# A change to a kernel

A Trainium2 kernel in raw Bass. Each change is traced through the code before it is run; then its result is given, and at the end why.

## The inputs

From the reference program:

~~~python
kernel_name = 'mk_gnn_preln_d1_gnn_r8_6d8190'
_drawn_inputs = setup_inputs
def setup_inputs(seed: int=0):
    np.random.seed(seed)
    _w = jnp.asarray
    def _rec_inputs():
        import jax
        import jax.numpy as jnp
        _gk = jax.random.key(seed)
        x = -0.0006008 + 1.001 * jax.random.normal(jax.random.fold_in(_gk, 1), (6250, 256), jnp.float32)
        _s = jax.random.randint(jax.random.fold_in(_gk, 2), (50000,), 0, 6250, jnp.int32)
        _d = jax.random.randint(jax.random.fold_in(_gk, 3), (50000,), 0, 6250, jnp.int32)
        _loop = jnp.arange(6250, dtype=jnp.int32)
        src = jnp.concatenate([_s, _d, _loop])
        dst = jnp.concatenate([_d, _s, _loop])
        _o = jnp.argsort(dst, stable=True)
        src = src[_o]
        dst = dst[_o]
        edge_attr_256 = -0.000128692 + 0.999872 * jax.random.normal(jax.random.fold_in(_gk, 12), (106250, 256), jnp.float32)
        return (x, src, dst, edge_attr_256)
    x, src, dst, edge_attr_256 = _rec_inputs()
    def _L0_gnn_setup():
        import jax, jax.numpy as jnp
        import numpy as np
        N_NODES = 1250
        N_EDGES = 20000
        D_IN = 256
        D_EDGE = 256
        D_HID = 256
        D_OUT = 256
        key = jax.random.key(seed)
        ks = jax.random.split(key, 12)
        s = 1.0 / np.sqrt(D_IN)
        se = 1.0 / np.sqrt(D_EDGE)
        sh = 1.0 / np.sqrt(D_HID)
        return {'nfeat': jax.random.normal(ks[0], (N_NODES, D_IN), dtype=jnp.float32), 'efeat': jax.random.normal(ks[1], (N_EDGES, D_EDGE), dtype=jnp.float32), 'src': jax.random.randint(ks[2], (N_EDGES,), 0, N_NODES, dtype=jnp.int32), 'dst': jax.random.randint(ks[3], (N_EDGES,), 0, N_NODES, dtype=jnp.int32), 'Wq': jax.random.uniform(ks[4], (D_IN, D_HID), jnp.float32, -s, s), 'bq': jax.random.uniform(ks[5], (D_HID,), jnp.float32, -s, s), 'Wk': jax.random.uniform(ks[6], (D_IN, D_HID), jnp.float32, -s, s), 'bk': jax.random.uniform(ks[7], (D_HID,), jnp.float32, -s, s), 'We': jax.random.uniform(ks[8], (D_EDGE, D_HID), jnp.float32, -se, se), 'be': jax.random.uniform(ks[9], (D_HID,), jnp.float32, -se, se), 'Wr': jax.random.uniform(ks[10], (D_HID, D_OUT), jnp.float32, -sh, sh), 'br': jax.random.uniform(ks[11], (D_OUT,), jnp.float32, -sh, sh)}
    _L0_gnn_all = _L0_gnn_setup()
    _L0_gnn_in = {k: v for k, v in _L0_gnn_all.items() if k in ('Wq', 'bq', 'Wk', 'bk', 'We', 'be', 'Wr', 'br')}
    del _L0_gnn_all
    return {'x': x, 'src': src, 'dst': dst, 'edge_attr_256': edge_attr_256, 'L0_gnn_Wq': _L0_gnn_in['Wq'], 'L0_gnn_bq': _L0_gnn_in['bq'], 'L0_gnn_Wk': _L0_gnn_in['Wk'], 'L0_gnn_bk': _L0_gnn_in['bk'], 'L0_gnn_We': _L0_gnn_in['We'], 'L0_gnn_be': _L0_gnn_in['be'], 'L0_gnn_Wr': _L0_gnn_in['Wr'], 'L0_gnn_br': _L0_gnn_in['br']}
def setup_inputs(seed=0):
    import zlib
    import numpy as np
    out = dict(_drawn_inputs(seed))
    spreads = {}
    factors = {'L0_gnn_br': 6.673}
    for name, (base, spread) in spreads.items():
        noise = np.random.default_rng([zlib.crc32(name.encode()), seed]).standard_normal(out[name].shape)
        drawn = base * np.exp(spread * noise) if base else spread * noise
        out[name] = jnp.asarray(drawn.astype(out[name].dtype))
    for name, factor in factors.items():
        out[name] = (out[name] * factor).astype(out[name].dtype)
    return out
~~~

## The kernel

This version passes the check below. Parts that the changes do not touch are left out, as marked.

~~~python
import numpy as np
import concourse.bass as bass
from concourse import mybir
from contextlib import ExitStack
LANES = 128
NODES = 6250
EDGES = 106250
D = 256
HALVES = D // LANES
BLOCKS = 52
ROWS = BLOCKS * LANES
TILES = 4
GROUP = TILES * LANES
GROUPS = -(-EDGES // GROUP)
UNROLL = 4
BODIES = GROUPS // UNROLL
CHUNKS = 2
GPART = GROUPS // CHUNKS
WIN = 48
PASSES = -(-NODES // WIN)
NO_NODE = -1
EPS = 1e-5
NODE_BLOCKS = 50
NODE_PAIRS = NODE_BLOCKS // 2
FIRST_PAIRS = 2
PAIR_ORDER = tuple(range(FIRST_PAIRS, NODE_PAIRS)) + tuple(range(FIRST_PAIRS))
BLOCK_ORDER = tuple(2 * v + i for v in PAIR_ORDER for i in range(2))
EDGE_PAIRS = TILES // 2
ALL_PAIRS = NODE_PAIRS + EDGE_PAIRS
ALL_BLOCKS = 2 * ALL_PAIRS
NORM_PARTS = ((0, 4), (4, 8), (8, 16), (16, 28), (28, 40), (40, NODE_BLOCKS), (NODE_BLOCKS, ALL_BLOCKS))
NODE_PARTS = len(NORM_PARTS) - 1
FIRST_PAIR = tuple(a // 2 for a, _ in NORM_PARTS)
NRING = 4
FIRST_Q = NRING
Q_BODIES = NODE_BLOCKS - FIRST_Q
Q_SPAN = 2 * LANES - WIN
CLEAR_AHEAD = 2
CLEAR_BODIES = NODE_BLOCKS - CLEAR_AHEAD
BR_LO = 32
STATS_AHEAD = 8
STATS_OF_PAIR = (4, 4) + (3,) * 8 + (4, 3, 3)
POOL_FROM = 5
VECTOR_PAIRS = range(14, 20)
ROOT_STEPS = (None, 1, 3, 7, 13, 16, None)
INVERSE_STEPS = (None, 1, 4, 8, 14, 17, None)
LEAD = 2
WARM_TURNS = 40
WARM_BETWEEN = 8
WARM_LAST = 20
EMPTY_BLOCK = -(-NODES // LANES)
EMPTY_STEP = PAIR_ORDER.index(EMPTY_BLOCK // 2)
STATIC_BODIES = BODIES - 2
KRING = 2 * UNROLL
K_STATIC = STATIC_BODIES - 2
FIRST_IDX = K_STATIC * UNROLL
OUT_LAG = 6
OUT_BODIES = BODIES - OUT_LAG
TAIL = tuple(range(OUT_BODIES, -(-NODES // LANES)))
OUT_SPAN = (OUT_LAG - 2) * LANES
LAST_TILES = -(-EDGES // LANES) - (GROUPS - 1) * TILES
assert 0 < LAST_TILES < TILES and (PASSES - 1) * WIN >= (OUT_BODIES + 1) * LANES
assert Q_SPAN + WIN <= CLEAR_AHEAD * LANES and CLEAR_BODIES <= K_STATIC and K_STATIC % 2 == 0 and Q_BODIES <= K_STATIC and PASSES * WIN <= NODE_BLOCKS * LANES
assert BODIES % 2 == 0 and Q_BODIES % 2 == 0 and BLOCKS == BODIES and (PASSES - 1) * WIN >= OUT_BODIES * LANES and len(TAIL) < NRING
assert NODE_BLOCKS * LANES >= PASSES * WIN and Q_BODIES + 2 < STATIC_BODIES
assert STATS_AHEAD + sum(STATS_OF_PAIR) == NODE_BLOCKS
assert EMPTY_BLOCK == NODE_BLOCKS - 1 and EMPTY_BLOCK % 2 == 1 and EMPTY_STEP < NODE_PAIRS - 1
assert GROUPS % UNROLL == 0 and GROUPS % CHUNKS == 0 and PASSES * WIN <= ROWS
def gnn_program(nc, x, dst_groups, dst_lanes, src_lanes, edges, Wq, bq, Wk, bk, We, be, Wr, br, out):
    F32, F32R = mybir.dt.float32, mybir.dt.float32r
    I32, I16, U32 = mybir.dt.int32, mybir.dt.int16, mybir.dt.uint32
    ALU, ACT, AX = mybir.AluOpType, mybir.ActivationFunctionType, mybir.AxisListType
    k_table = nc.dram_tensor("k_table", (EMPTY_BLOCK * LANES, D), F32, kind="Internal").ap()
    q_table = nc.dram_tensor("q_table", (2, NODE_BLOCKS * LANES, D), F32R, kind="Internal").ap()
    rel_table = nc.dram_tensor("rel_table", (GROUPS, GROUP), I16, kind="Internal").ap()
    x_blocks = x.rearrange("(b p) d -> b p d", p=LANES)
    out_blocks = out.rearrange("(b p) d -> b p d", p=LANES)
    k_blocks = k_table.rearrange("(b p) d -> b p d", p=LANES)
    q_blocks = q_table.rearrange("s (b p) d -> s b p d", p=LANES)
    ctx = ExitStack()
    with ctx:
        def sb(name, shape, dt):
            return ctx.enter_context(nc.sbuf_tensor(name, shape, dt))
        def pb(name, shape):
            return ctx.enter_context(nc.psum_tensor(name, shape, F32))
        def sem(name):
            return ctx.enter_context(nc.semaphore(name))
        ident = sb("ident", [LANES, LANES], F32)
        window_cols = sb("window_cols", [LANES, WIN], I16)
        pass_start = sb("pass_start", [LANES, PASSES], F32)
        lane_wrap = sb("lane_wrap", [2 * WIN, 1], F32)
        nought = sb("nought", [LANES, 1], F32)
        lane_node = sb("lane_node", [2 * WIN, PASSES], F32)
        lane_raw = lane_node
        lane_id = sb("lane_id", [2 * WIN, 1], F32)
        src_idx = sb("src_idx", [LANES, GROUPS, TILES], I32)
        dst_idx = sb("dst_idx", [LANES, GROUPS, TILES], I32)
        rel_idx = dst_idx[:].bitcast(F32)
        rel_g = sb("rel_g", [GPART, CHUNKS, GROUP], I16)
        top_g = sb("top_g", [GPART, CHUNKS], F32)
        low_g = sb("low_g", [GPART, CHUNKS], F32)
        win_g = sb("win_g", [GPART, CHUNKS], F32)
        ranges = sb("ranges", [LANES, 2, GROUPS], F32)
        spans = sb("spans", [LANES, GROUPS], F32)
        span = sb("span", [LANES, 1], F32)
        behind = sb("behind", [LANES, 1], F32)
        before = sb("before", [LANES, 1], F32)
# ... lines 108 to 127 left out
        def norm_of(a, part):
            return a[:, NORM_PARTS[part][0]:NORM_PARTS[part][1]]
        def at(a, k):
            return a[:, k:k + 1]
# ... lines 132 to 134 left out
        ft = sb("ft", [LANES, HALVES, ROWS], F32)
        edge = sb("edge", [LANES, 4, HALVES, GROUP], F32)
        edge_hi = sb("edge_hi", [LANES, 2, HALVES, GROUP], F32R)
        edge_lo = sb("edge_lo", [LANES, 2, HALVES, GROUP], F32R)
        k_rows = sb("k_rows", [LANES, KRING, TILES, D], F32)
        idx = sb("idx", [LANES, 4, TILES], I32)
# ... lines 141 to 146 left out
        m_lo = sb("m_lo", [LANES, 2, TILES * D], F32R)
        x_edge = edge[:, UNROLL - 1].rearrange("p h e -> p (h e)").rearrange("p (t d) -> p t d", d=D)
        x_all = ft[:].rearrange("p h r -> p (h r)").rearrange("p (b d) -> p b d", d=D)
        out_x = pre[:, 0].rearrange("p (s d) -> p s d", d=D)
# ... lines 151 to 162 left out
        def pair_ring(own, more):
            own = own[:].rearrange("p (a b) d -> p a (b d)", a=2)
            more = more.rearrange("p (a n) -> p a n", a=2)
            return (own[:, 0], own[:, 1], more[:, 0], more[:, 1])
# ... lines 167 to 190 left out
        s_wsplit = sem("node_weights_split")
        s_esplit = sem("edge_weights_split")
        s_zero = sem("zeroed")
        s_const = sem("constants_ready")
        s_later = sem("later_constants_ready")
        s_rsplit = sem("output_weights_split")
        s_blank = sem("bias_operands_blank")
        s_x = [sem(f"x_loaded_{c}") for c in range(NODE_PARTS)]
        s_x0 = sem("x_of_first_pair_loaded")
        s_mean0 = sem("means_of_first_pair_ready")
        s_xedge = sem("x_rows_of_first_edges_gathered")
        s_bias = sem("bias_rows_added")
        s_bhi = sem("bias_hi_ready")
        s_blo = sem("bias_lo_ready")
        s_bqrow = sem("bias_rows_in_q_windows")
        s_norm = sem("layernorm_step")
        s_var = sem("variance_ready")
        s_root = sem("deviation_ready")
        s_inv = sem("reciprocal_ready")
        s_mean = sem("means_ready")
        s_rstd = sem("rstd_ready")
        s_shift = sem("shift_ready")
        s_stats = sem("row_statistics_ready")
        s_cleared = sem("ft_blocks_cleared")
        s_unused = sem("unused_columns_cleared")
        s_hn0 = sem("hn_of_first_blocks_ready")
        s_hn1 = sem("hn_of_second_blocks_ready")
        s_hT = sem("h_transposed")
        s_hhi = sem("hT_hi_ready")
        s_hlo = sem("hT_lo_ready")
        s_kp = sem("k_product_done")
        s_qp = sem("q_product_done")
        s_kcopy = sem("k_copied")
        s_qhi = sem("q_hi_ready")
        s_qlo = sem("q_lo_ready")
        s_kstore = [sem(f"k_table_stored_{v}") for v in range(NRING)]
        s_qfirst = [sem(f"first_q_stored_{v}") for v in range(FIRST_PAIRS)]
        s_xq = sem("q_x_loaded")
        s_hq = sem("q_h_ready")
        s_hqT = sem("q_h_transposed")
        s_hqhi = sem("q_hT_hi_ready")
        s_hqlo = sem("q_hT_lo_ready")
        s_qnp = sem("next_q_product_done")
        s_qnhi = sem("next_q_hi_ready")
        s_qnlo = sem("next_q_lo_ready")
        s_qnext = sem("next_q_stored")
        s_edge = [sem(f"edge_loaded_{u}") for u in range(UNROLL)]
        s_row = [sem(f"rel_row_loaded_{u}") for u in range(UNROLL)]
        s_win = [sem(f"q_window_loaded_{u}") for u in range(UNROLL)]
        s_rows = [sem(f"k_rows_gathered_{u}") for u in range(KRING)]
        s_go = sem("gathers_may_start")
        s_wrote = sem("gather_descriptors_written")
        s_go_act = sem("scalar_may_go_on")
        s_idx = sem("idx_ready")
        s_ehi = sem("edge_hi_ready")
        s_elo = sem("edge_lo_ready")
        s_gap = sem("gap_ready")
        s_pick1 = sem("pick_rows_of_bias_set")
        s_pick = sem("pick_ready")
        s_send = sem("send_ready")
        s_prod = sem("edge_product_done")
        s_pre = sem("pre_ready")
        s_mhi = sem("m_hi_ready")
        s_mlo = sem("m_lo_ready")
        s_sum = sem("sum_done")
        s_part = sem("part_ready")
        s_turn = sem("part_transposed")
        s_ft = sem("ft_added")
        s_xo = sem("out_x_loaded")
        s_xtail = sem("tail_x_loaded")
        s_fhi = sem("ft_hi_ready")
        s_flo = sem("ft_lo_ready")
        s_outp = sem("out_product_done")
        s_fin = sem("out_ready")
        s_out = sem("out_stored")
        s_tail = sem("tail_stored")
        s_blank_sums = sem("sum_rows_blank")
        s_nought = sem("nought_ready")
        s_go_sp = sem("sync_may_go_on")
        def after(eng, semaphore, n):
            if isinstance(n, int) and n < 0:
                return
            eng.wait_ge(semaphore, n + 1)
        def k_stored(eng, i):
            if i < 0:
                return
            eng.wait_ge(s_kstore[i % NRING], 16 * (i // NRING + 1 + (1 if i == NODE_PAIRS - 1 else 0)))
        def one_block(blocks, b):
            if isinstance(b, int):
                return blocks[b]
            return blocks[bass.ds(b, 1)].rearrange("a p d -> (a p) d")
        def one(t, b):
            return t[:, bass.ds(b, 1), :].rearrange("p b d -> p (b d)")
        def visit(it, u):
            body, slot = it + u // UNROLL, u % UNROLL
            return body, slot, body * UNROLL + slot, body // BODIES, body % BODIES
        def window_start(eng, w, ps):
            if isinstance(ps, int) and ps == 0:
                return w
            return nc.s_assert_within(eng.snap(w + ps * WIN), 0, NODE_BLOCKS * LANES - WIN, skip_runtime_bounds_check_because=(
                "either there is one pass, or the window table is all zeros"))
        def passes_of(eng):
            eng.wait_ge(s_tab, 1)
            return eng.value_load(more_passes[0:1, 0:1], min_val=0, max_val=PASSES - 1) * BODIES + BODIES
        def pairs_of_passes(eng):
            eng.wait_ge(s_tab, 1)
            return eng.value_load(more_passes[0:1, 0:1], min_val=0, max_val=PASSES - 1) * (BODIES // 2) + BODIES // 2
        def place_of(it, u):
            if isinstance(it, int):
                return it % 2 * UNROLL + u, it // 2
            pair, half = it
            return half * UNROLL + u, pair
        def body_of(it):
            return it if isinstance(it, int) else it[0] * 2 + it[1]
        SPAN_STEPS = 2 * CHUNKS + 11
        REL_STEPS = SPAN_STEPS + 1 + CHUNKS
        PREP_STEPS = SPAN_STEPS + 4 + CHUNKS + 2
        def out_block(it):
            return (it + OUT_BODIES) % BODIES
        def k_place(i, j):
            if i == NODE_PAIRS - 1 and j == 1:
                return p_turn[:, 1, 0:D]
            return p_sum[:, i % 2, j * D:(j + 1) * D]
        def x_rows(k):
            return x_all[:, BLOCK_ORDER[k], :] if k < NODE_BLOCKS else x_edge[:, k - NODE_BLOCKS, :]
        block = ctx.enter_context(nc.Block())
        @block.sync
        def _(sp):
            def load_x(c):
                first, end = NORM_PARTS[c]
                for b0, b1 in ((first + FIRST_Q, min(end + FIRST_Q, NODE_BLOCKS)), (0, end - Q_BODIES)):
                    if b0 < b1:
                        sp.dma_start(x_all[:, b0:b1, :], x_blocks[b0:b1].rearrange("b p d -> p b d"))\
                            .then_inc(s_x[c], 16)
            def load_weight(w_ap, dst, loaded):
                sp.dma_start(dst, w_ap.rearrange("(h p) n -> p h n", p=LANES)).then_inc(loaded, 16)
# ... lines 327 to 346 left out
            def store_first_q(v):
                after(sp, s_qhi, 2 * v + 1)
                after(sp, s_qlo, 2 * v + 1)
                for b in (2 * v, 2 * v + 1):
                    sp.dma_start(q_blocks[:, b].rearrange("s p d -> p s d").bitcast(F32),
                                 q_parts[:, b].bitcast(F32)).then_inc(s_qfirst[v], 16)
            def load_edge(it, u):
                body, slot, n, _, gb = visit(it, u)
                after(sp, s_elo, n - 4)
                g = gb * UNROLL + slot
                src = edges[g] if isinstance(g, int) else edges[bass.ds(g, 1)].rearrange("a p h e -> (a p) h e")
                sp.dma_start(edge[:, slot], src).then_inc(s_edge[slot], 16)
            for i in range(NODE_PAIRS):
                if i < NODE_PAIRS - 1:
# ... lines 361 to 389 left out
            def load_row(it, u):
                body, slot, n, _, gb = visit(it, u)
                after(sp, s_pick, n - 4)
                g = gb * UNROLL + slot
                sp.dma_start(rel_row[:, slot, :], rel_table[bass.ds(g, 1), :].to_broadcast([2 * WIN, GROUP]))\
                    .then_inc(s_row[slot], 16)
            def load_window(it, u):
                body, slot, n, ps, gb = visit(it, u)
                g = gb * UNROLL + slot
                w = sp.value_load(win_tab[0:1, bass.ds(g, 1)], min_val=0, max_val=NODES - WIN)
                w0 = window_start(sp, w, ps)
                after(sp, s_prod, n - 4)
                for s in range(2):
                    sp.dma_start(q_win[s * WIN:(s + 1) * WIN, slot, :].bitcast(F32),
                                 q_table[s, bass.ds(w0, WIN), :].bitcast(F32)).then_inc(s_win[slot], 16)
            def load_next_x(it):
                source = one_block(x_blocks, it + FIRST_Q)
                after(sp, s_hq, it - 1)
                sp.dma_start(xq, source).then_inc(s_xq, 16)
            def store_next_q(it):
                if isinstance(it, int):
                    target = q_blocks[:, it + FIRST_Q].rearrange("s p d -> p s d")
                else:
                    target = q_blocks[:, bass.ds(it + FIRST_Q, 1)].rearrange("s a p d -> (a p) s d")
                after(sp, s_qnhi, it)
                after(sp, s_qnlo, it)
                sp.dma_start(target.bitcast(F32), q_next.bitcast(F32)).then_inc(s_qnext, 16)
# ... lines 417 to 432 left out
            def load_tail_x():
                for t, b in enumerate(TAIL):
                    sp.dma_start(out_x[:, 1 + t, :], x_blocks[b]).then_inc(s_xtail, 16)
            def load_out_x(it):
                source = one_block(x_blocks, out_block(it))
                after(sp, s_fin, it - 1)
                sp.dma_start(out_x[:, 0, :], source).then_inc(s_xo, 16)
            def store_out(it):
                target = one_block(out_blocks, out_block(it))
                after(sp, s_fin, it)
                sp.dma_start(target, result[:, 0, :]).then_inc(s_out, 16)
            def loads(it):
                if not isinstance(it, int):
                    sp.wait_ge(s_qnext, (it - 2) * 16)
                elif it > 2:
                    sp.wait_ge(s_qnext, (min(it, Q_BODIES + 2) - 2) * 16)
                for u in range(UNROLL):
                    if u == 1 and (not isinstance(it, int) or it > 1):
                        store_next_q(it - 2)
                    load_edge(it, u)
                    load_row(it, u)
                    load_window(it, u)
                    if u == 2 and (not isinstance(it, int) or it < Q_BODIES):
                        load_next_x(it)
                    if u == 3:
                        if not isinstance(it, int) or it > 1:
                            store_out(it - 2)
                        load_out_x(it - 1)
            def later_loads(it):
                for u in range(UNROLL):
                    load_edge(it, u)
                    load_row(it, u)
                    load_window(it, u)
                    if u == 3:
                        store_out(it - 2)
                        load_out_x(it - 1)
# ... lines 469 to 487 left out
        def _(pool):
            linked = [0]
            def link(ins):
                linked[0] += 1
                ins.then_inc(s_norm, 1)
                pool.wait_ge(s_norm, linked[0])
# ... lines 494 to 506 left out
            def mean_of_first_pair():
                m = minus_mean[:, 0:2]
                pool.wait_ge(s_stats, 2)
                link(nc.gpsimd.tensor_tensor(m, stats[:, 0:2, 1], stats[:, 0:2, 4], ALU.add))
                nc.gpsimd.tensor_scalar(m, m, -0.5, None, ALU.mult).then_inc(s_mean0, 1)
            def mean(part):
                blocks = slice(NORM_PARTS[part][0] if part > 0 else 2, NORM_PARTS[part][1])
                m = minus_mean[:, blocks]
                pool.wait_ge(s_stats, NORM_PARTS[part][1])
                link(nc.gpsimd.tensor_tensor(m, stats[:, blocks, 1], stats[:, blocks, 4], ALU.add))
                nc.gpsimd.tensor_scalar(m, m, -0.5, None, ALU.mult).then_inc(s_mean, 1)
            def variance(part):
                blocks = slice(*NORM_PARTS[part])
                d, v = (norm_of(a, part) for a in (diff, var))
                link(nc.gpsimd.tensor_tensor(d, stats[:, blocks, 1], stats[:, blocks, 4], ALU.subtract))
                link(nc.gpsimd.tensor_tensor(d, d, d, ALU.mult))
                link(nc.gpsimd.tensor_scalar(d, d, D / 4.0, None, ALU.mult))
                link(nc.gpsimd.tensor_tensor(v, stats[:, blocks, 2], stats[:, blocks, 5], ALU.add))
                link(nc.gpsimd.tensor_tensor(v, d, v, ALU.add))
                nc.gpsimd.tensor_scalar(v, v, 1.0 / D, EPS, ALU.mult, ALU.add).then_inc(s_var, 1)
            def refine(part):
                d, v, r = (norm_of(a, part) for a in (diff, var, rstd))
                pool.wait_ge(s_var, part + 1)
                pool.wait_ge(s_inv, part + 1)
                link(nc.gpsimd.tensor_tensor(d, r, r, ALU.mult))
                link(nc.gpsimd.tensor_tensor(d, d, v, ALU.mult))
                link(nc.gpsimd.tensor_scalar(d, d, -0.5, 1.5, ALU.mult, ALU.add))
                nc.gpsimd.tensor_tensor(r, r, d, ALU.mult).then_inc(s_rstd, 1)
# ... lines 535 to 543 left out
            def pool_centre(i):
                k = 2 * i
                pool.wait_ge(s_mean, max(p for p, f in enumerate(FIRST_PAIR) if f <= i) + 1)
                if i in (POOL_FROM, VECTOR_PAIRS.stop):
                    pool.wait_ge(s_hn0, i)
                after(pool, s_hT, i - 2)
                nc.gpsimd.tensor_scalar(hn[:, k % NRING, :], x_rows(k), at(minus_mean, k), 0.0,
                                        ALU.add, ALU.max).then_inc(s_hn0, 1)
# ... lines 552 to 605 left out
            def gather(it, u, tiles=TILES):
                _, slot, n, _, _ = visit(body_of(it), u)
                place, _ = place_of(it, u)
                fixed = isinstance(n, int)
                if not fixed:
                    after(pool, s_idx, n - FIRST_IDX)
                elif n < UNROLL:
                    pool.wait_ge(s_src, 16)
                after(pool, s_pre, n - KRING)
                if not isinstance(it, int):
                    pool.sem_inc(s_go, 1)
                for j in range(tiles):
# ... lines 618 to 643 left out
        def _(act):
            def deviation(part):
                act.wait_ge(s_var, part + 1)
                nc.scalar.activation(norm_of(root, part), norm_of(var, part), ACT.Sqrt).then_inc(s_root, 1)
# ... lines 648 to 661 left out
            def h_hi(i):
                after(act, s_hT, i)
                after(act, s_kp, i - NRING)
                nc.scalar.activation(pair_hi[i % NRING], p_turn[:, i % 2, :], ACT.Copy).then_inc(s_hhi, 1)
# ... lines 666 to 688 left out
            def first_q_high(v):
                after(act, s_qp, v)
                for j in range(2):
                    nc.scalar.activation(q_parts[:, 2 * v + j, 0], p_first[:, v, j], ACT.Copy,
                                         scale=at(rstd, BLOCK_ORDER.index(2 * v + j))).then_inc(s_qhi, 1)
            def copy_idx(it, u):
                _, slot, n, _, gb = visit(it, u)
                nc.scalar.copy(idx[:, slot, :], src_idx[:, bass.ds(gb * UNROLL + slot, 1), :]
                               .rearrange("p a t -> p (a t)")).then_inc(s_idx, 1)
            def edge_high(it, u):
                body, slot, n, _, _ = visit(it, u)
                act.wait_ge(s_edge[slot], 16 * (body + 1))
                after(act, s_prod, n - 2)
                nc.scalar.activation(edge_hi[:, slot % 2], edge[:, slot], ACT.Copy).then_inc(s_ehi, 1)
            for i in range(2):
                for j in range(2):
# ... lines 705 to 737 left out
            def make_pick(it, u):
                body, slot, n, ps, _ = visit(it, u)
                act.wait_ge(s_row[slot], 16 * (body + 1))
                after(act, s_pick, n - 1)
                if not isinstance(it, int):
                    act.sem_inc(s_go_act, 1)
                nc.scalar.activation(gap[:], rel_row[:, slot, :], ACT.Abs, scale=-1.0,
# ... lines 745 to 748 left out
            def message_high(it, u, tiles=TILES):
                _, slot, n, _, _ = visit(it, u)
                cols = slice(0, tiles * D)
                after(act, s_pre, n)
                nc.scalar.activation(m_hi[:, slot % 2, cols], p_edge[:, slot % 2, cols], ACT.Relu).then_inc(s_mhi, 1)
            def take_sum(it, u):
                _, slot, n, _, _ = visit(it, u)
                after(act, s_sum, n)
                after(act, s_turn, n - 2)
                nc.scalar.activation(sum_rows[0:WIN, slot % 2, :], p_sum[0:WIN, 0, 0:D], ACT.Copy)\
                    .then_inc(s_part, 1)
            def ft_high(it):
                block_cols = bass.ds(out_block(it) * LANES, LANES)
                after(act, s_ft, it * UNROLL - 2)
                after(act, s_outp, it - 1)
                if not isinstance(it, int):
                    act.sem_inc(s_go_act, 1)
                nc.scalar.activation(hT_hi[:, 0, :].rearrange("p (h n) -> p h n", h=HALVES),
                                     ft[:, :, block_cols], ACT.Copy).then_inc(s_fhi, 1)
            def next_h(it):
                after(act, s_hqT, it - 1)
                act.wait_ge(s_xq, (it + 1) * 16)
                if not isinstance(it, int):
                    act.sem_inc(s_go_act, 1)
                nc.scalar.activation(hq, xq, ACT.Relu, bias=shift[:, bass.ds(it, 1)],
                                     scale=rstd[:, bass.ds(it, 1)]).then_inc(s_hq, 1)
            def next_h_high(it):
                after(act, s_hqT, it)
                after(act, s_qnp, it - 1)
                nc.scalar.activation(hT_hi[:, 1, :], p_next, ACT.Copy).then_inc(s_hqhi, 1)
            def next_q_high(it):
                after(act, s_qnp, it)
                if not (isinstance(it, int) and it == 0):
                    act.wait_ge(s_qnext, it * 16)
                nc.scalar.activation(q_next[:, 0, :], p_next, ACT.Copy).then_inc(s_qnhi, 1)
            def output_bias_high():
                act.wait_ge(s_brload, 16 * 2)
                act.wait_ge(s_blank, 4)
                nc.scalar.activation(br_rows[0:1, :], br_raw[0:1, :], ACT.Copy).then_inc(s_bhi, 1)
                nc.scalar.activation(br_high[BR_LO:BR_LO + 1, :], br_raw[BR_LO:BR_LO + 1, :], ACT.Copy)\
                    .then_inc(s_bhi, 1)
            def steps(it, first=False, q=False):
                for u in range(UNROLL):
                    if not isinstance(it, int) or it * UNROLL + u + 3 >= FIRST_IDX:
                        copy_idx(it, u + 3)
                    edge_high(it, u + 2)
# ... lines 795 to 822 left out
            def tail_high(t):
                b = TAIL[t]
                nc.scalar.activation(hT_hi[:, 1 + t, :].rearrange("p (h n) -> p h n", h=HALVES),
                                     ft[:, :, b * LANES:(b + 1) * LANES], ACT.Copy).then_inc(s_fhi, 1)
# ... lines 827 to 851 left out
        def _(dve):
            linked = [0]
            def link(ins):
                linked[0] += 1
                ins.then_inc(s_prep, 1)
                dve.wait_ge(s_prep, linked[0])
# ... lines 858 to 869 left out
            def stats_done(i):
                return STATS_AHEAD + sum(STATS_OF_PAIR[:i])
            def inverse(part):
                dve.wait_ge(s_root, part + 1)
                nc.vector.reciprocal(norm_of(rstd, part), norm_of(root, part)).then_inc(s_inv, 1)
# ... lines 875 to 883 left out
            def h_lo(i):
                after(dve, s_hhi, i)
                after(dve, s_kp, i - NRING)
                nc.vector.tensor_tensor(pair_lo[i % NRING], p_turn[:, i % 2, :], pair_hi[i % NRING].bitcast(F32),
                                        ALU.subtract).then_inc(s_hlo, 1)
            def first_q_low(v):
                for j in range(2):
                    after(dve, s_qhi, 2 * v + j)
                    nc.vector.scalar_tensor_tensor(q_parts[:, 2 * v + j, 1], p_first[:, v, j],
                                                   at(rstd, BLOCK_ORDER.index(2 * v + j)),
                                                   q_parts[:, 2 * v + j, 0].bitcast(F32), ALU.mult, ALU.subtract)\
                        .then_inc(s_qlo, 1)
            def take_ranges():
                dve.wait_ge(s_ranges, 1)
                link(nc.vector.tensor_copy(ranges[:].rearrange("p r (g c) -> p r c g", c=CHUNKS), p_ranges))
                link(nc.vector.tensor_tensor(spans[:], ranges[:, 1, :], ranges[:, 0, :], ALU.subtract))
            def widest_span():
                dve.wait_ge(s_later, 3)
                link(nc.vector.tensor_reduce(span[:], spans[:], axis=AX.X, op=ALU.max))
                link(nc.vector.scalar_tensor_tensor(ahead[:], ranges[:, 0, :], float(NODES - WIN), body_base[:],
                                                    ALU.min, ALU.subtract))
            def ends_of_windows():
                link(nc.vector.tensor_reduce(behind[:], ahead[:], axis=AX.X, op=ALU.min))
                link(nc.vector.tensor_reduce(before[:], ahead[:], axis=AX.X, op=ALU.max))
            def order_of_windows():
                link(nc.vector.tensor_scalar(in_order[:], behind[:], float(-OUT_SPAN), None, ALU.is_ge))
                link(nc.vector.tensor_scalar(before[:], before[:], float(Q_SPAN), None, ALU.is_le))
                link(nc.vector.tensor_tensor(in_order[:], in_order[:], before[:], ALU.mult))
                link(nc.vector.tensor_scalar(narrow[:], span[:], float(WIN - 1), None, ALU.is_le))
                link(nc.vector.tensor_tensor(narrow[:], narrow[:], in_order[:], ALU.mult))
# ... lines 914 to 922 left out
            def group_starts():
                nc.vector.scalar_tensor_tensor(win_g[:], low_g[:], float(NODES - WIN),
                                               narrow[0:GPART, :].to_broadcast([GPART, CHUNKS]),
                                               ALU.min, ALU.mult).then_inc(s_prep, 1)
            def group_nodes(c):
                dve.wait_ge(s_prep, SPAN_STEPS + 1)
                nc.vector.tensor_tensor(rel_g[:, c, :], dst_g[:, c, :], win_g[:, c:c + 1].to_broadcast([GPART, GROUP]),
                                        ALU.subtract).then_inc(s_prep, 1)
            def window_table():
                dve.wait_ge(s_prep, PREP_STEPS - 1)
                nc.vector.tensor_tensor(lane_node[:], lane_raw[:], lane_wrap[:].to_broadcast([2 * WIN, PASSES]),
                                        ALU.subtract).then_inc(s_prep, 1)
                dve.wait_ge(s_prep, PREP_STEPS)
                dve.sem_inc(s_tab, 1)
# ... lines 937 to 941 left out
            dve.wait_ge(s_wsplit, 1)
            nc.vector.tensor_tensor(w_lo[:, :, 0:D], w_raw[:, :, 0:D], w_hi[:, :, 0:D].bitcast(F32),
                                    ALU.subtract).then_inc(s_klow, 1)
            for k in range(NORM_PARTS[0][1], STATS_AHEAD):
                row_statistics(k)
            dve.wait_ge(s_const, 3)
            inverse(0)
            for i in range(NODE_PAIRS):
                h_lo(i)
                if i + 2 in VECTOR_PAIRS:
                    vector_centre(i + 2)
                for k in range(stats_done(i), stats_done(i + 1)):
                    row_statistics(k)
                if i in INVERSE_STEPS:
                    inverse(INVERSE_STEPS.index(i))
                if i == 14:
                    dve.wait_ge(s_dst, 16)
                if i in (14, 15):
                    link(nc.vector.tensor_reduce(top_g[:, i - 14:i - 13], dst_g[:, i - 14], axis=AX.X, op=ALU.max))
                if i in (16, 17):
                    link(nc.vector.tensor_reduce(low_g[:, i - 16:i - 15], dst_g[:, i - 16].bitcast(U32), axis=AX.X,
                                                 op=ALU.min))
                if i == 18:
                    dve.wait_ge(s_wload, 16 * 4)
                    nc.vector.tensor_tensor(bias_raw[:, 0, :], bias_raw[:, 0, :], bias_raw[:, 1, :], ALU.add)\
                        .then_inc(s_bias, 1)
                    dve.wait_ge(s_bias, 1)
                    nc.vector.tensor_tensor(bias_raw[:, 0, :], bias_raw[:, 0, :], bias_raw[:, 2, :], ALU.add)\
                        .then_inc(s_bias, 1)
                if i == 19:
                    dve.wait_ge(s_wsplit, 2)
                    nc.vector.tensor_tensor(w_lo[:, :, D:2 * D], w_raw[:, :, D:2 * D],
                                            w_hi[:, :, D:2 * D].bitcast(F32), ALU.subtract).then_inc(s_blo, 1)
                if i == 21:
                    take_ranges()
                if i == 22:
                    widest_span()
                if i == 23:
                    ends_of_windows()
                if i == 22:
                    dve.wait_ge(s_bhi, 1)
                    nc.vector.tensor_tensor(bq_lo[:], bias_raw[:, 0, :], bq_hi[:].bitcast(F32), ALU.subtract)\
                        .then_inc(s_blo, 1)
                if i == 20:
                    for k in range(NODE_BLOCKS, ALL_BLOCKS):
                        row_statistics(k)
            order_of_windows()
            group_starts()
            for c in range(CHUNKS):
                group_nodes(c)
            inverse(NODE_PARTS)
            window_starts()
            window_table()
            def edge_low(it, u):
                body, slot, n, _, _ = visit(it, u)
                after(dve, s_ehi, n)
                nc.vector.tensor_tensor(edge_lo[:, slot % 2], edge[:, slot], edge_hi[:, slot % 2].bitcast(F32),
                                        ALU.subtract).then_inc(s_elo, 1)
            def make_send(it, u):
                body, slot, n, ps, gb = visit(it, u)
                after(dve, s_sum, n - 2)
                rel = rel_idx[:, bass.ds(gb * UNROLL + slot, 1), :].rearrange("p a t -> p (a t)")
                rel = rel.unsqueeze(2).to_broadcast([LANES, TILES, WIN])
                cols = window_cols[:].unsqueeze(1).to_broadcast([LANES, TILES, WIN])
                if isinstance(ps, int):
                    nc.vector.tensor_tensor(send[:, slot % 2], rel, cols, ALU.is_equal).then_inc(s_send, 1)
                else:
                    nc.vector.scalar_tensor_tensor(send[:, slot % 2], rel, pass_start[:, bass.ds(ps, 1)], cols,
                                                   ALU.subtract, ALU.is_equal).then_inc(s_send, 1)
            def add_rows(it, u, last=False):
                _, slot, n, _, _ = visit(body_of(it), u)
                place, turn = place_of(it, u)
                tiles = LAST_TILES if last and u == UNROLL - 1 else TILES
                cols = slice(0, tiles * D)
                if not (last and u + LEAD >= UNROLL):
                    dve.wait_ge(s_wrote, TILES * (n + LEAD))
                after(dve, s_prod, n)
                if isinstance(n, int) and n == 0:
                    after(dve, s_kcopy, ALL_BLOCKS - 1)
                else:
                    dve.wait_ge(s_rows[place], 16 * TILES * (turn if place > 0 else turn - 1) + 16 * tiles)
                nc.vector.tensor_tensor(p_edge[:, slot % 2, cols], p_edge[:, slot % 2, cols],
                                        k_rows[:, place].rearrange("p t d -> p (t d)")[:, cols], ALU.add)\
                    .then_inc(s_pre, 1)
            def message_low(it, u, tiles=TILES):
                _, slot, n, _, _ = visit(it, u)
                cols = slice(0, tiles * D)
                after(dve, s_mhi, n)
                nc.vector.scalar_tensor_tensor(m_lo[:, slot % 2, cols], p_edge[:, slot % 2, cols], 0.0,
                                               m_hi[:, slot % 2, cols].bitcast(F32), ALU.max, ALU.subtract)\
                    .then_inc(s_mlo, 1)
            def window_of(it, u):
                _, slot, _, ps, gb = visit(it, u)
                w = dve.value_load(win_tab[0:1, bass.ds(gb * UNROLL + slot, 1)], min_val=0, max_val=NODES - WIN)
                return window_start(dve, w, ps)
            def add_sum(it, u, w0):
                _, slot, n, _, _ = visit(it, u)
                after(dve, s_turn, n)
                window = ft[:, :, bass.ds(w0, WIN)]
                turned = p_turn[:, 0, 0:D].rearrange("p (h n) -> p h n", h=HALVES)[:, :, 0:WIN]
                nc.vector.tensor_tensor(window, window, turned, ALU.add).then_inc(s_ft, 1)
            def ft_low(it):
                block_cols = bass.ds(out_block(it) * LANES, LANES)
                after(dve, s_ft, it * UNROLL - 1)
                after(dve, s_outp, it - 1)
                nc.vector.tensor_tensor(hT_lo[:, 0, :].rearrange("p (h n) -> p h n", h=HALVES),
                                        ft[:, :, block_cols],
                                        hT_hi[:, 0, :].bitcast(F32).rearrange("p (h n) -> p h n", h=HALVES),
                                        ALU.subtract).then_inc(s_flo, 1)
            def finish(it):
                after(dve, s_outp, it)
                dve.wait_ge(s_xo, (it + 1) * 16)
                if not (isinstance(it, int) and it == 0):
                    dve.wait_ge(s_out, it * 16)
                nc.vector.tensor_tensor(result[:, 0, :], p_res, out_x[:, 0, :], ALU.add).then_inc(s_fin, 1)
            def next_h_low(it):
                after(dve, s_hqhi, it)
                after(dve, s_qnp, it - 1)
                nc.vector.tensor_tensor(hT_lo[:, 1, :], p_next, hT_hi[:, 1, :].bitcast(F32), ALU.subtract)\
                    .then_inc(s_hqlo, 1)
            def next_q_low(it):
                after(dve, s_qnhi, it)
                nc.vector.tensor_tensor(q_next[:, 1, :], p_next, q_next[:, 0, :].bitcast(F32), ALU.subtract)\
                    .then_inc(s_qnlo, 1)
            def clear(b, blocks=1):
                nc.vector.memset(ft[:, :, b * LANES:(b + blocks) * LANES], 0.0).then_inc(s_cleared, 1)
            def output_bias_low():
                dve.wait_ge(s_bhi, 3)
                nc.vector.tensor_tensor(br_rows[BR_LO:BR_LO + 1, :], br_raw[BR_LO:BR_LO + 1, :],
                                        br_high[BR_LO:BR_LO + 1, :].bitcast(F32), ALU.subtract).then_inc(s_blo, 1)
            def steps(at_it, first=False, q=False):
                it = body_of(at_it)
                for u in range(UNROLL):
                    if not (first and u < 3):
                        w0 = window_of(it, u - 3)
                    if u == 3 and isinstance(it, int) and it <= CLEAR_BODIES:
                        dve.wait_ge(s_cleared, it + 1)
                    if u == 2:
                        after(dve, s_fhi, it)
                    if u == 3:
                        after(dve, s_flo, it)
                    add_rows(at_it, u)
                    make_send(it, u)
                    if not (first and u < 3):
                        add_sum(it, u - 3, w0)
                    edge_low(it, u + 2)
                    message_low(it, u)
                    if u == 0 and isinstance(it, int) and it < CLEAR_BODIES:
                        clear(it + CLEAR_AHEAD)
                    if u == 0 and first:
                        dve.wait_ge(s_unused, 1)
                    if u == 3 and first:
                        output_bias_low()
                    if u == 1 and q:
                        next_h_low(it)
                    if u == 3 and q:
                        next_q_low(it)
                    if u == 2:
                        if not first:
                            finish(it - 1)
                        ft_low(it)
            for v in range(FIRST_PAIRS):
                first_q_low(v)
            for i in range(NODE_PAIRS, ALL_PAIRS):
                h_lo(i)
            dve.wait_ge(s_esplit, 1)
            nc.vector.tensor_tensor(we_lo[:], we_raw[:], we_hi[:].bitcast(F32), ALU.subtract).then_inc(s_esplit, 1)
            dve.wait_ge(s_rsplit, 1)
            nc.vector.tensor_tensor(wr_lo[:], wr_raw[:], wr_hi[:].bitcast(F32), ALU.subtract).then_inc(s_rsplit, 1)
            dve.wait_ge(s_lanes, 16)
            nc.vector.tensor_tensor(rel_idx, dst_idx[:], win_f[:].unsqueeze(2).to_broadcast(
                [LANES, GROUPS, TILES]), ALU.subtract).then_inc(s_prep, 1)
            for u in range(2):
                edge_low(0, u)
            dve.wait_ge(s_hn0, ALL_PAIRS)
            dve.wait_ge(s_hn1, ALL_PAIRS)
            clear(0, CLEAR_AHEAD)
            dve.wait_ge(s_prep, PREP_STEPS + 1)
            pairs = pairs_of_passes(dve)
            steps(0, first=True, q=True)
            for it in range(1, K_STATIC):
                steps(it, q=it < Q_BODIES)
            dve.wait_ge(s_cleared, CLEAR_BODIES + 1)
            with dve.Fori(K_STATIC // 2, pairs - 1) as pair:
                steps((pair, 0))
                steps((pair, 1))
            steps((pairs - 1, 0))
            bodies = pairs * 2
            def tail_low(t):
                b = TAIL[t]
                dve.wait_ge(s_fhi, bodies + t + 1)
                nc.vector.tensor_tensor(hT_lo[:, 1 + t, :].rearrange("p (h n) -> p h n", h=HALVES),
                                        ft[:, :, b * LANES:(b + 1) * LANES],
                                        hT_hi[:, 1 + t, :].bitcast(F32).rearrange("p (h n) -> p h n", h=HALVES),
                                        ALU.subtract).then_inc(s_flo, 1)
            def last_steps(it):
                for u in range(3):
                    w0 = window_of(it, u - 3)
                    if u == 2:
                        after(dve, s_fhi, it)
                    add_rows((pairs - 1, 1), u, True)
                    make_send(it, u)
                    add_sum(it, u - 3, w0)
                    if u < 2:
# ... lines 1146 to 1173 left out
        def _(pe):
            def split_product(target, a_hi, a_lo, b_hi, b_lo, start=True, stop=True):
                for h in range(HALVES):
                    for n, (a, b) in enumerate(((a_hi, b_hi), (a_hi, b_lo), (a_lo, b_hi))):
                        ins = nc.tensor.matmul(target, a(h), b[:, h, :], start=(start and h == 0 and n == 0),
                                               stop=(stop and h == HALVES - 1 and n == 2))
                return ins
            wk_hi, wk_lo = w_hi[:, :, 0:D], w_lo[:, :, 0:D]
            wq_hi, wq_lo = w_hi[:, :, D:2 * D], w_lo[:, :, D:2 * D]
            def turned(t, u):
                return lambda h: t[:, u, h * LANES:(h + 1) * LANES]
            def turned_pair(ring, i, j):
                return lambda h: ring[i % NRING][:, j * D + h * LANES:j * D + (h + 1) * LANES]
            def turn_h(i):
                after(pe, s_hn0, i)
                after(pe, s_hn1, i)
                after(pe, s_hlo, i - 2)
                for j in range(2):
                    for h in range(HALVES):
                        ins = nc.tensor.transpose(p_turn[:, i % 2, j * D + h * LANES:j * D + (h + 1) * LANES],
                                                  hn[:, (2 * i + j) % NRING, h * LANES:(h + 1) * LANES], ident[:])
                ins.then_inc(s_hT, 1)
            def k_product(i):
                after(pe, s_hhi, i)
                after(pe, s_hlo, i)
                after(pe, s_kcopy, 2 * (i - 2) + 1)
                for j in range(1 if i == EMPTY_STEP else 2):
                    ins = split_product(k_place(i, j), turned_pair(pair_hi, i, j),
                                        turned_pair(pair_lo, i, j), wk_hi, wk_lo)
                    if i == NODE_PAIRS - 1 and j == 0:
                        ins.then_inc(s_kp, 1)
                ins.then_inc(s_kp, 1)
            def first_q_product(v):
                i = PAIR_ORDER.index(v)
                for j in range(2):
                    ins = split_product(p_first[:, v, j], turned_pair(pair_hi, i, j), turned_pair(pair_lo, i, j),
                                        wq_hi, wq_lo)
                ins.then_inc(s_qp, 1)
            pe.wait_ge(s_const, 3)
            def turn_ident(times, bank=p_edge):
                for _ in range(times):
                    nc.tensor.transpose(bank[:, 0, 0:LANES], ident[:], ident[:])
            turn_ident(WARM_TURNS)
            turn_h(0)
            turn_h(1)
            turn_ident(WARM_BETWEEN)
            def turn_ranges():
                pe.wait_ge(s_prep, 2 * CHUNKS)
                for r, ends in enumerate((low_g, top_g)):
                    for c in range(CHUNKS):
                        ins = nc.tensor.transpose(p_ranges[:, r, c, :], ends[:, c:c + 1].to_broadcast([GPART, LANES]),
                                                  ident[0:GPART, 0:GPART])
                ins.then_inc(s_ranges, 1)
            pe.wait_ge(s_klow, 1)
            for i in range(NODE_PAIRS):
                k_product(i)
                if i == 19:
                    turn_ranges()
                if i + 2 < NODE_PAIRS:
                    turn_h(i + 2)
            pe.wait_ge(s_blo, 1)
            pe.wait_ge(s_prep, 2 * CHUNKS + 1)
            for v in range(FIRST_PAIRS):
                first_q_product(v)
            after(pe, s_kcopy, NODE_BLOCKS - 1)
            for i in range(NODE_PAIRS, ALL_PAIRS):
                turn_h(i)
            for i in range(NODE_PAIRS, ALL_PAIRS):
                k_product(i)
            turn_ident(WARM_LAST, p_turn)
            def edge_product(it, u, tiles=TILES):
                body, slot, n, _, _ = visit(it, u)
                if isinstance(n, int) and n < 2:
                    after(pe, s_elo, n)
                after(pe, s_pick, n)
                pe.wait_ge(s_win[slot], 32 * (body + 1))
                after(pe, s_mlo, n - 2)
                for j in range(tiles):
                    target = p_edge[:, slot % 2, j * D:(j + 1) * D]
                    tile = slice(j * LANES, (j + 1) * LANES)
                    split_product(target, lambda h: edge_hi[:, slot % 2, h, tile],
                                  lambda h: edge_lo[:, slot % 2, h, tile], we_hi, we_lo, stop=False)
                    ins = nc.tensor.matmul(target, pick[:, slot % 2, tile], q_win[:, slot, :],
                                           start=False, stop=True)
                ins.then_inc(s_prod, 1)
            def turn_part(it, u):
                _, slot, n, _, _ = visit(it, u)
                after(pe, s_part, n)
                after(pe, s_ft, n - 1)
                for h in range(HALVES):
                    ins = nc.tensor.transpose(p_turn[:, 0, h * LANES:(h + 1) * LANES],
                                              sum_rows[:, slot % 2, h * LANES:(h + 1) * LANES], ident[:])
                ins.then_inc(s_turn, 1)
            def window_sum(it, u, tiles=TILES):
                _, slot, n, _, _ = visit(it, u)
                after(pe, s_mlo, n)
                after(pe, s_part, n - 1)
                for j in range(tiles):
                    for m in (m_hi, m_lo):
                        ins = nc.tensor.matmul(p_sum[0:WIN, 0, 0:D], send[:, slot % 2, j, :],
                                               m[:, slot % 2, j * D:(j + 1) * D],
                                               start=(j == 0 and m is m_hi), stop=(j == tiles - 1 and m is m_lo))
                ins.then_inc(s_sum, 1)
            def out_product(target, u):
                nc.tensor.matmul(target, bias_lanes[:], br_rows[:], start=True, stop=False)
                return split_product(target, turned(hT_hi, u), turned(hT_lo, u), wr_hi, wr_lo, start=False)
            def turn_next_h(it):
                after(pe, s_hq, it)
                after(pe, s_qnlo, it - 1)
                for h in range(HALVES):
                    ins = nc.tensor.transpose(p_next[:, h * LANES:(h + 1) * LANES], hq[:, h * LANES:(h + 1) * LANES],
                                              ident[:])
                ins.then_inc(s_hqT, 1)
            def next_q_product(it):
                after(pe, s_hqhi, it)
                after(pe, s_hqlo, it)
                split_product(p_next, turned(hT_hi, 1), turned(hT_lo, 1), wq_hi, wq_lo).then_inc(s_qnp, 1)
            def emit(it):
                after(pe, s_fhi, it)
                after(pe, s_flo, it)
                after(pe, s_fin, it - 1)
                out_product(p_res, 0).then_inc(s_outp, 1)
            def steps(it, first=False, q=False):
                for u in range(UNROLL):
                    edge_product(it, u + 1)
                    if not (first and u < 1):
                        window_sum(it, u - 1)
                    if not (first and u < 2):
                        turn_part(it, u - 2)
                    if u == 0 and q:
# ... lines 1304 to 1325 left out
            def tail_product(t):
                pe.wait_ge(s_flo, bodies + t + 1)
                out_product(p_tail[:, t, 0:D], 1 + t).then_inc(s_outp, 1)
# ... lines 1329 to 1348 left out
def kernel(x, src, dst, edge_attr_256, L0_gnn_Wq, L0_gnn_bq, L0_gnn_Wk, L0_gnn_bk, L0_gnn_We, L0_gnn_be,
# ... lines 1350 to 1373 left out
    args = [nc.dram_tensor(name, a.shape, mybir.dt.from_np(a.dtype), kind="ExternalInput").ap()
            for name, a in arrays.items()]
    out = nc.dram_tensor("out_rows", (ROWS, D), mybir.dt.float32, kind="ExternalOutput").ap()
# ... lines 1377 to 1380 left out
~~~

## The check

Each version is built for the chip and then run in the instruction-level simulator with its race detector on. The run must end, and the outputs must be finite and agree with the reference within bounds. A version can fail by a data race, a semaphore race, a deadlock, NaN or inf, wrong values, a read of memory that it has not written, or a refusal by the build. The simulator fills memory that was never written with NaN and refuses most reads of bytes that still belong to an earlier tile.

## Change 1, to the kernel above

~~~diff
--- before.py
+++ after.py
@@ -45,6 +45,7 @@
 ROOT_STEPS = (None, 1, 3, 7, 13, 16, None)
 INVERSE_STEPS = (None, 1, 4, 8, 14, 17, None)
 LEAD = 2
+IN_HALVES = tuple(range(2, 3 * UNROLL))
 WARM_TURNS = 40
 WARM_BETWEEN = 8
 WARM_LAST = 20
@@ -244,6 +245,7 @@
         s_idx = sem("idx_ready")
         s_ehi = sem("edge_hi_ready")
         s_elo = sem("edge_lo_ready")
+        s_ehalf = sem("first_half_of_edge_lo_ready")
         s_gap = sem("gap_ready")
         s_pick1 = sem("pick_rows_of_bias_set")
         s_pick = sem("pick_ready")
@@ -995,8 +997,17 @@
             def edge_low(it, u):
                 body, slot, n, _, _ = visit(it, u)
                 after(dve, s_ehi, n)
+                if isinstance(n, int) and n in IN_HALVES:
+                    nc.vector.tensor_tensor(edge_lo[:, slot % 2, 0], edge[:, slot, 0],
+                                            edge_hi[:, slot % 2, 0].bitcast(F32), ALU.subtract).then_inc(s_ehalf, 1)
+                    return
                 nc.vector.tensor_tensor(edge_lo[:, slot % 2], edge[:, slot], edge_hi[:, slot % 2].bitcast(F32),
                                         ALU.subtract).then_inc(s_elo, 1)
+            def edge_low_rest(it, u):
+                _, slot, n, _, _ = visit(it, u)
+                if isinstance(n, int) and n in IN_HALVES:
+                    nc.vector.tensor_tensor(edge_lo[:, slot % 2, 1], edge[:, slot, 1],
+                                            edge_hi[:, slot % 2, 1].bitcast(F32), ALU.subtract).then_inc(s_elo, 1)
             def make_send(it, u):
                 body, slot, n, ps, gb = visit(it, u)
                 after(dve, s_sum, n - 2)
@@ -1086,6 +1097,7 @@
                         add_sum(it, u - 3, w0)
                     edge_low(it, u + 2)
                     message_low(it, u)
+                    edge_low_rest(it, u + 2)
                     if u == 0 and isinstance(it, int) and it < CLEAR_BODIES:
                         clear(it + CLEAR_AHEAD)
                     if u == 0 and first:
@@ -1243,8 +1255,7 @@
             turn_ident(WARM_LAST, p_turn)
             def edge_product(it, u, tiles=TILES):
                 body, slot, n, _, _ = visit(it, u)
-                if isinstance(n, int) and n < 2:
-                    after(pe, s_elo, n)
+                after(pe, s_elo, n)
                 after(pe, s_pick, n)
                 pe.wait_ge(s_win[slot], 32 * (body + 1))
                 after(pe, s_mlo, n - 2)
~~~

### Trace

1. The diff, hunk by hunk.
   - `IN_HALVES = tuple(range(2, 12))`: a constant naming groups 2 to 11.
   - `s_ehalf`: one new semaphore.
   - `edge_low`: for an int n in 2..11 it writes only half 0 of `edge_lo[:, slot % 2]` and increments `s_ehalf`. The new `edge_low_rest` writes half 1 and increments `s_elo`.
   - DVE `steps`: calls `edge_low_rest(it, u + 2)` after `message_low(it, u)`.
   - PE `edge_product`: `after(pe, s_elo, n)` becomes unconditional.

2. Operands. `edge` is [128, 4, 2, 512] F32, while `edge_hi` and `edge_lo` are [128, 2, 2, 512] F32R. `edge_lo[:, slot % 2, 0]`, `edge[:, slot, 0]` and `edge_hi[:, slot % 2, 0].bitcast(F32)` are each [128, 512], all in SBUF and all starting at partition 0. The engine, the operation and the dtypes match the whole-tile form. Halves 0 and 1 together cover HALVES = 2, so no byte of `edge_lo` stays unwritten. No SBUF is added.

3. Does one more semaphore fit? The Trainium skill gives 256 hardware semaphores per core. The printed lists hold 6 + 4 + 2 + 4 + 4 + 4 + 8 = 32, and the printed singles are somewhat under a hundred. The 24 lines left out just before them could add about two dozen more. The sum stays under the 256 on the core, of which some are reserved. Nothing waits on `s_ehalf`, so no wait can be met by a wrong increment of it. It ends at 10.

4. Is each group counted exactly once in `s_elo`?
   - The prologue runs `edge_low(0, 0)` and `edge_low(0, 1)`: n = 0 and 1 are not in the tuple, so `s_elo` goes to 2.
   - `steps(0)` at u = 0: `edge_low(0, 2)` has n = 2 and does half 0, then `message_low(0, 0)`, then the rest, giving `s_elo` = 3.
   - At u = 2, `visit(0, 4)` gives body 1, slot 0, n = 4, and the rest gives 5.
   - `steps(2)` at u = 1: n = 11, and the rest gives 12.
   - At u = 2: n = 12 takes the whole form, giving 13, and `edge_low_rest` does nothing.

   So `s_elo` reaches n + 1 exactly when group n is complete, in group order, from one engine.

5. Do the paths outside `steps` lose their second half? GROUPS = 208, BODIES = 52, STATIC_BODIES = 50 and K_STATIC = 48. The loop, `steps((pairs - 1, 0))` and `last_steps` carry a register body, so `isinstance(n, int)` is false and the whole form is used. Int values 2 to 11 arise only in `steps(0)` to `steps(2)`. There both calls take the same `(it, u + 2)`. The body of `if u < 2:` in `last_steps` is left out, but it needs no call to the new function, since its n is not an int.

6. Does PE read half 1 too early? Formerly `edge_product` for n ≥ 2 leaned on `after(pe, s_mlo, n - 2)`, because `message_low(n - 2)` followed `edge_low(n)` on DVE. Half 1 now comes after that message, so this wait alone would no longer cover it. The unconditional `after(pe, s_elo, n)` does. For n = 2 it waits for 3, which only the rest of group 2 supplies. Half 0 carries a different semaphore, so is it covered? It is an earlier DVE instruction. The Trainium skill states that the VectorE queue is strict FIFO. Its VectorE page also warns that the drain after an op is no data-visibility fence for a directly following op. Here `message_low` stands between the halves, and the reader waits for the increment of the later one. The half-0 write is behind it.

7. Can the next writers overtake the late half?
   - `edge_high(n + 2)` overwrites `edge_hi[:, slot % 2]`, which the rest of group n reads. It waits `after(act, s_prod, n)`. Product n has waited for `s_elo` ≥ n + 1, so the rest of n has read its half. This chain passes through the new PE wait.
   - `load_edge` for group n + 4 overwrites `edge[:, slot]` and waits for `s_elo` ≥ n + 1. For n = 2, group 6 needs 3, reached only after the second half has read slot 2.
   - `edge_low(n + 2)` and its rest overwrite `edge_lo`, read by product n. `edge_low` first waits for `s_ehi` of n + 2, which waited for `s_prod` of n. The rest stands later on the same queue, behind that same wait.

8. Are the inputs of the rest present? `edge[:, slot, 1]` and `edge_hi[..., 1]` are covered by `after(dve, s_ehi, n)` in `edge_low`. `edge_high` itself waited for the slot's DMA at `16 * (body + 1)`. Between the two halves only `message_low` runs, which touches `p_edge`, `m_hi` and `m_lo`. No neighbour overlaps.

9. Can the later increment close a cycle? Product 2 waits for `s_elo` = 3, which follows `message_low(0)`. That needs `s_mhi` of 0, which needs `s_pre` of 0, from `add_rows(0, 0)` earlier in the same DVE step, which needs `s_prod` of 0. Product 2 already waited for `s_mlo` of 0, so the added dependency is one DVE instruction beyond an existing one. In general product n depends on DVE step n − 2, whose waits concern product n − 2, `s_sum` of n − 4 via `make_send`, the turn of n − 5 and the gather credit `s_wrote` for group n − 1. The first three are issued on PE before product n in `edge_product(u + 1)`, `window_sum(u - 1)`, `turn_part(u - 2)` order, and the old `s_mlo` wait already stood behind the gather credit. `load_edge(6)` waits for the rest of 2, and group 6 is needed only by `edge_high(6)`, four groups later. No cycle appears.

10. The register case of the PE wait. In the loop `after` yields `wait_ge(s_elo, n + 1)`, the same expression that `s_pick` uses. From group 12 on, `edge_low(n)` at step n − 2 comes before `message_low(n - 2)`, so the wait is already satisfied when the retained `s_mlo` wait is. At the end, n = 207 of a single pass needs `s_elo` = 208. That is one increment per group, assuming the group's low part is formed in `last_steps`, as its product requires.

11. Values. Each element is still `edge - edge_hi`, written once, so the arithmetic is unchanged. The riskiest new access is PE's read of `edge_lo[:, slot % 2, 1]` for groups 2 to 11, now written after `message_low`. It is closed by `after(pe, s_elo, n)` for every n, and that same line protects `edge_hi` through `s_prod`. The forecast is a pass.

Verdict before the run: it passes the check (chance of passing: 93 in 100).

### Result

The version passed the check. It also gave the right result on a Trainium2 chip.

## Why change 1 passed

A near version failed with a data race:

~~~text
RaceCondition: Single-core race (core 0)
READ(edge_lo) without proper synchronization with prior op WRITE(edge_lo) which is DVE instruction #140, but this READ is only synchronized with DVE instructions through #139.
Prior Instruction I-12796 : DVE TensorTensor out=[dt.float32r@edge_lo_set+512:[[2048, 128], [1, 512]]] in=[dt.float32@edge_set+2560:[[4096, 128], [1, 512]], dt.float32@edge_hi_set+512:[[2048, 128], [1, 512]]] op=AluOpType.subtract  update:S[edge_lo_ready]++1
[cut]
~~~

From that version to this one:

~~~diff
--- before.py
+++ after.py
@@ -1256,6 +1256,5 @@
             def edge_product(it, u, tiles=TILES):
                 body, slot, n, _, _ = visit(it, u)
-                if isinstance(n, int) and n < 2:
-                    after(pe, s_elo, n)
+                after(pe, s_elo, n)
                 after(pe, s_pick, n)
                 pe.wait_ge(s_win[slot], 32 * (body + 1))
~~~

The pass holds because `edge_product` now runs `after(pe, s_elo, n)` for every group. The weak place is the second half of `edge_lo`: for n in 2..11, `edge_low_rest` writes it after `message_low` of group n - 2. The retained wait `after(pe, s_mlo, n - 2)` therefore no longer covers it. Only the later half increments `s_elo`, so n + 1 means both halves are written; half 0 stands earlier on the DVE queue, which the Trainium skill calls strict FIFO. The same wait carries to `edge_high`, which waits for `s_prod` before overwriting `edge_hi`.

The near version differs in one place: its wait stood under `if isinstance(n, int) and n < 2:`. Its message names a write of `edge_lo_set+512`, reading `edge_set+2560`. With 1024 elements per slot, 2560 is slot 2, half 1, and the write carries `edge_lo_ready`: this is `edge_low_rest`. The reader was ordered only through DVE #139 while the write is #140. Likely the reader is a matmul of `edge_product` and #139 is `message_low`; the message as printed names neither.

In the original passing kernel the `n < 2` guard sufficed, because the whole `edge_low` preceded `message_low`. The deciding rule, that a read must be synchronized with the prior write of what it reads, comes from the message.

The trace in hindsight. The forecast was right. Step 6 decided it: the `s_mlo` wait no longer covers half 1 and the unconditional `s_elo` wait does, as the near version's race confirms.

Step 9 has two false statements. It says group 6 "is needed only by `edge_high(6)`"; `edge_low` and `edge_low_rest` read `edge[:, slot]` too. Its list of what DVE step n - 2 waits on is incomplete: `s_rows`, `s_mhi`, `s_ehi` and, at some u, `s_fhi`, `s_flo` and `s_cleared`, among others, also stand there. The old `s_mlo` wait already stood behind those, so no cycle follows.

Step 3's total guesses at omitted declarations, and steps 5 and 10 lean on `last_steps`, partly left out. The pass settles the semaphore space, the deadlock question and the last group's count.

To carry over. When part of a producer's write is moved behind an instruction whose semaphore the reader relied on, check that the reader waits for an increment made by the last part or by a later compute instruction of the same engine, for every group that is split.
